# A change to a kernel

A Trainium2 kernel in Tile. Each change is traced through the code before it is run; then its result is given, and at the end why.

## The inputs

The reference program's inputs, by name, type and shape:

~~~text
L0_attn_x: float32 [4, 1024, 128]
L0_attn_W_in: float32 [128, 512]
L0_attn_conv_w: float32 [256, 4]
L0_attn_conv_b: float32 [256]
L0_attn_W_xproj: float32 [256, 40]
L0_attn_W_dt: float32 [8, 256]
L0_attn_b_dt: float32 [256]
L0_attn_A_log: float32 [256, 16]
L0_attn_D: float32 [256]
L0_attn_W_out: float32 [256, 128]
L0_ffn_wg: float32 [128, 8]
L0_ffn_w1: float32 [8, 128, 512]
L0_ffn_b1: float32 [8, 512]
L0_ffn_w2: float32 [8, 512, 128]
L0_ffn_b2: float32 [8, 128]
L1_attn_Wq: float32 [128, 128]
L1_attn_Wk: float32 [128, 128]
L1_attn_Wv: float32 [128, 128]
L1_attn_Wo: float32 [128, 128]
L1_attn_Wf1: float32 [128, 8]
L1_attn_Wf2: float32 [8, 128]
L1_attn_Wg1: float32 [128, 8]
L1_attn_Wg2: float32 [8, 128]
L1_attn_norm_weight: float32 [128]
L1_ffn_phi_w: float32 [2048, 128]
L1_ffn_phi_b: float32 [2048]
L1_ffn_expert_w: float32 [64, 128, 128]
L1_ffn_expert_b: float32 [64, 128]
~~~

## The kernel

This version passes the check below. Parts that the changes do not touch are left out, as marked.

~~~python
from contextlib import ExitStack
import concourse.bass as bass
import concourse.tile as tile
from concourse import mybir
from concourse._compat import with_exitstack
from concourse.masks import make_identity, make_upper_triangular
F32 = mybir.dt.float32
I32 = mybir.dt.int32
BF16 = mybir.dt.bfloat16
AF = mybir.ActivationFunctionType
ALU = mybir.AluOpType
AX = mybir.AxisListType
PSUM = bass.MemoryType.PSUM
DRAM = bass.MemoryType.DRAM
P = 128
B, S, D = 4, 1024, 128
T = B * S
NT = T // P
EPS = 1e-5
E, K, H, CAP = 8, 2, 512, 1024
NHC = H // P
NSLOT = E * CAP
NSB = NSLOT // P
DI, DS, DC, DR = 256, 16, 4, 8
NC = DI // P
XO = (0, 32, 64)
POOL_STATES = frozenset(n for n in range(DS) if n * 6 % DS >= 6)
NE, PS = 64, 32
NS = NE * PS
NSC = NS // P
NH, HD = 16, 8
GO = 32
ENGINES = {
# ... lines 34 to 36 left out
COLS = {}
# ... lines 38 to 48 left out
NCOLS = _n
@with_exitstack
def macaron_kernel(ctx: ExitStack, tc: tile.TileContext, a: dict, out: bass.AP):
    nc = tc.nc
    const = ctx.enter_context(tc.tile_pool(name="const", bufs=1))
    small = ctx.enter_context(tc.tile_pool(name="small", bufs=2))
    dram = ctx.enter_context(tc.tile_pool(name="dram", bufs=1, space=DRAM))
    x = const.tile([P, NT, D], F32, name="x")
# ... lines 57 to 59 left out
    def load(name, shape, pool=const, eng=nc.scalar):
        t = pool.tile(shape, F32, name=name, tag=name)
        eng.dma_start(out=t, in_=a[name])
        return t
    cols = load("cols", [P, NCOLS])
    wg = load("wg", [D, E])
    ident = const.tile([P, P], F32, name="ident")
    make_identity(nc, ident)
    eps_t = const.tile([P, 1], F32, name="eps_t")
    nc.gpsimd.memset(eps_t, EPS)
    half_t = const.tile([P, 1], F32, name="half_t")
    nc.gpsimd.memset(half_t, -0.5)
    y2_d = dram.tile([K * T + NSLOT, D], F32, name="y2_d")
    zero = const.tile([P, 512], F32, name="zero")
# ... lines 74 to 80 left out
    def ln_begin(tag):
        return (
            const.tile([P, NT, 2], F32, name=f"mv{tag}"),
            const.tile([P, NT], F32, name=f"rstd{tag}"),
            const.tile([P, NT], F32, name=f"nmr{tag}"),
        )
    def ln_sums(ln, j0, n=4):
        for j in range(j0, j0 + n):
            st = small.tile([P, 6], F32, name="st", bufs=4)
            nc.vector.bn_stats(st, x[:, j, :])
            nc.vector.bn_aggr(ln[0][:, j, :], st)
    def ln_eps(ln, j0, n=4):
        nc.vector.tensor_scalar(
            ln[1][:, j0 : j0 + n], ln[0][:, j0 : j0 + n, 1], EPS, None, ALU.add
        )
    def ln_stats(ln, j0, n=4):
        ln_sums(ln, j0, n)
        ln_eps(ln, j0, n)
    def ln_pow(ln, j0, n=4):
        js = slice(j0, j0 + n)
        nc.gpsimd.tensor_tensor(
            ln[1][:, js], ln[1][:, js], half_t.to_broadcast([P, n]), ALU.pow
        )
    def ln_minus(ln, j0, n=4):
        mv, rstd, nmr = ln
        js = slice(j0, j0 + n)
        nc.vector.scalar_tensor_tensor(
            nmr[:, js], mv[:, js, 0], -1.0, rstd[:, js], ALU.mult, ALU.mult
        )
    def ln_root(ln, j0, n=4):
        ln_pow(ln, j0, n)
        ln_minus(ln, j0, n)
    def ln_group(ln, j0):
        ln_stats(ln, j0)
        ln_root(ln, j0)
    def ln_apply(dst, j, ln):
        _, rstd, nmr = ln
        nc.scalar.activation(
            dst, x[:, j, :], AF.Identity, bias=nmr[:, j : j + 1], scale=rstd[:, j : j + 1]
        )
    def moe_layer(w1, w2, b2, tag, ln, gate):
        xn_d = dram.tile([T, D], F32, name=f"xn_d{tag}")
        with ExitStack() as s:
            rp = s.enter_context(tc.tile_pool(name=f"route{tag}", bufs=1))
            src = rp.tile([P, NSB], I32, name="src")
            dest = rp.tile([P, NSB], I32, name="dest")
            with ExitStack() as s1:
                tp = s1.enter_context(tc.tile_pool(name=f"rtmp{tag}", bufs=1))
                wk = s1.enter_context(tc.tile_pool(name=f"rwork{tag}", bufs=4))
                ps = s1.enter_context(tc.tile_pool(name=f"rps{tag}", bufs=2, space=PSUM))
                ps1 = s1.enter_context(tc.tile_pool(name=f"rps1{tag}", bufs=1, space=PSUM))
                def iota(name, shape, pattern, base=0, mult=0, dtype=F32):
                    t = tp.tile(shape, dtype, name=name)
                    nc.gpsimd.iota(
                        t, pattern, base=base, channel_multiplier=mult,
                        allow_small_or_imprecise_dtypes=True,
                    )
                    return t
                tri_f = tp.tile([P, P], F32, name="tri_f")
                make_upper_triangular(nc, tri_f, val=1.0, diag=False)
                tri = tp.tile([P, P], BF16, name="tri")
                nc.gpsimd.tensor_copy(tri, tri_f)
                colp = ps1.tile([P, P], F32, name="colp")
                ones = tp.tile([P, P], BF16, name="ones")
# ... lines 145 to 150 left out
                keep = tp.tile([P, E, K * NT], F32, name="keep")
                nc.gpsimd.memset(keep, 1.0)
                nc.gpsimd.memset(keep[:, :, 0:1], 0.0)
                mask = tp.tile([P, E, 1 + K * NT], BF16, name="mask")
# ... lines 155 to 158 left out
                m = tp.tile([P, K, NT], F32, name="m")
                t1 = tp.tile([P, NT], F32, name="t1")
                end = tp.tile([P, K, NT], F32, name="end")
                sc = tp.tile([P, NT, E], F32, name="sc")
                eq = tp.tile([P, NT, E], F32, name="eq")
                xn_v = xn_d.rearrange("(j p) d -> p j d", p=P)
                def top_two(lg, js, w):
                    bc = [P, w, E]
                    rev_b = rev.unsqueeze(1).to_broadcast(bc)
# ... lines 168 to 188 left out
                for j in range(0, NT, 4):
                    if j % 8 == 0:
                        lg = ps.tile([P, 8, E], F32, name="lg")
                    xn = wk.tile([P, 4, D], F32, name="xn")
                    pt = ps.tile([P, 4, P], F32, name="pt")
# ... lines 194 to 197 left out
                    xT = wk.tile([P, 4, P], F32, name="xT")
# ... lines 199 to 205 left out
                C = K * NT
                tot = ps1.tile([P, E * C], F32, name="tot")
                nc.tensor.matmul(tot, ones, mask[:, :, 0:C], start=True, stop=True)
                pre = ps1.tile([P, E * C], F32, name="pre")
                nc.tensor.matmul(pre, tri, mask[:, :, 1:], start=True, stop=True)
                pos = tp.tile([P, E * C], F32, name="pos")
# ... lines 212 to 217 left out
                slot = tp.tile([P, C], F32, name="slot")
# ... lines 219 to 222 left out
                full = tp.tile([P, C], F32, name="full")
                nc.vector.tensor_tensor(full, slot, end_f, ALU.is_ge)
                slot_i = tp.tile([P, C], I32, name="slot_i")
# ... lines 226 to 228 left out
                hl_i = tp.tile([P, 2, C], I32, name="hl_i")
                nc.vector.tensor_scalar(hl_i[:, 0, :], slot_i, P - 1, None, ALU.bitwise_and)
                nc.vector.tensor_scalar(hl_i[:, 1, :], slot_i, 7, None, ALU.logical_shift_right)
                hl = tp.tile([P, 2, C], BF16, name="hl")
                nc.vector.tensor_copy(hl, hl_i)
                inv = ps1.tile([P, 2, NSB], F32, name="inv")
                W = 8
                for c0 in range(0, C, W):
                    cs = slice(c0, c0 + W)
                    lo = wk.tile([P, W, P], BF16, name="lo")
# ... lines 239 to 243 left out
                    hi = wk.tile(hb, BF16, name="hi")
# ... lines 245 to 248 left out
                    hv = wk.tile([P, W, 2, NSB], BF16, name="hv")
# ... lines 250 to 258 left out
                none = tp.tile([P, NSB], F32, name="none")
                nc.vector.tensor_scalar(none, inv[:, 1, :], 0.0, None, ALU.is_equal)
                nc.vector.tensor_tensor(none, none, spare, ALU.mult)
                row = tp.tile([P, NSB], F32, name="row")
# ... lines 263 to 268 left out
                d = tp.tile([P, NT], F32, name="d")
                nc.gpsimd.tensor_tensor(d, m[:, 1, :], m[:, 0, :], ALU.subtract)
                nc.scalar.activation(d, d, AF.Exp)
                g1 = tp.tile([P, NT], F32, name="g1")
# ... lines 273 to 278 left out
            with ExitStack() as s1:
                gp = s1.enter_context(tc.tile_pool(name=f"gath{tag}", bufs=20))
                wk = s1.enter_context(tc.tile_pool(name=f"ework{tag}", bufs=3))
                ps = s1.enter_context(tc.tile_pool(name=f"eps{tag}", bufs=2, space=PSUM))
                psh = s1.enter_context(tc.tile_pool(name=f"epsh{tag}", bufs=4, space=PSUM))
                NBLK = NSB // 4
                gs, dTs, hTs, eos = {}, {}, {}, {}
                spacer = wk.tile([P, 1], F32, name="spacer")
                def gather(c):
                    gs[c] = gp.tile([P, D], F32, name="g")
                    nc.gpsimd.indirect_dma_start(
                        out=gs[c], out_offset=None, in_=xn_d,
                        in_offset=bass.IndirectOffsetOnAxis(ap=src[:, c : c + 1], axis=0),
                    )
                def scatter(c):
                    d = nc.gpsimd.indirect_dma_start(
                        out=y2_d,
                        out_offset=bass.IndirectOffsetOnAxis(ap=dest[:, c : c + 1], axis=0),
                        in_=eos[c // 4][:, c % 4, :], in_offset=None,
                    )
                    tc.declare_no_dep(d.ins, group=f"rows{tag}", reason="rows of their own")
                    tc.add_to_no_dep_group(f"rows{tag}", d.ins)
                def turn(blk):
                    pt = ps.tile([P, 4, P], F32, name="pt")
                    for i in range(4):
                        nc.tensor.transpose(pt[:, i, :], gs.pop(blk * 4 + i), ident)
                    dTs[blk] = wk.tile([P, 4 * P], F32, name="dT")
                    nc.vector.tensor_copy(dTs[blk], pt.rearrange("p i q -> p (i q)"))
                def hidden(blk):
                    e = blk * 4 * P // CAP
                    dT = dTs.pop(blk)
                    hT = hTs[blk] = wk.tile([P, NHC, 4 * P], F32, name="hT")
                    for hc in range(NHC):
                        ph = psh.tile([P, 4 * P], F32, name="ph")
# ... lines 313 to 319 left out
                def output(blk):
                    e = blk * 4 * P // CAP
                    hT = hTs.pop(blk)
                    po = ps.tile([P, 4, D], F32, name="po")
# ... lines 324 to 329 left out
                    eos[blk] = wk.tile([P, 4, D], F32, name="eo", bufs=4)
# ... lines 331 to 333 left out
                AHEAD = 4
# ... lines 335 to 355 left out
    def combine(yp, gate, ln, n=2):
        y_v = y2_d[: K * T, :].rearrange("(k j p) d -> p k j d", k=K, p=P)
        ys = {}
        def bring(j):
            if j < NT:
                y = ys[j] = yp.tile([P, K, 4, D], F32, name="y")
                for k in range(K):
                    nc.sync.dma_start(out=y[:, k, :, :], in_=y_v[:, k, j : j + 4, :])
        def second(j, i):
            nc.vector.scalar_tensor_tensor(
                ys[j][:, 1, i, :], ys[j][:, 1, i, :], gate[:, 1, j + i : j + i + 1],
                x[:, j + i, :], ALU.mult, ALU.add,
            )
        def pieces(j):
            y = ys[j]
            for i in range(4):
                nc.scalar.activation(
                    y[:, 0, i, :], y[:, 0, i, :], AF.Copy,
                    scale=gate[:, 0, j + i : j + i + 1],
                )
            second(j, 0)
            second(j, 1)
            yield
            second(j, 2)
            second(j, 3)
            yield
            nc.vector.tensor_tensor(
                x[:, j : j + 4, :], y[:, 0, :, :], y[:, 1, :, :], ALU.add
            )
            yield
            ln_sums(ln, j, 2)
            yield
            ln_sums(ln, j + 2, 2)
            ln_eps(ln, j)
            yield
            ln_pow(ln, j)
            yield
            del ys[j]
            bring(j + 4 * n)
            yield
            ln_minus(ln, j)
            yield
        return bring, pieces
    def run(pieces):
        for _ in pieces:
            pass
    def mamba_layer(ln, ln_next, first):
        HB = 512
        NJ = HB // P
        bc_d = dram.tile([B, 2, 2, DS, HB], F32, name="bc_d")
        with ExitStack() as s:
            wp = s.enter_context(tc.tile_pool(name="mw", bufs=1))
            xp = s.enter_context(tc.tile_pool(name="mx", bufs=2))
            bp = s.enter_context(tc.tile_pool(name="mb", bufs=2))
            tp = s.enter_context(tc.tile_pool(name="mtmp", bufs=2))
            wk = s.enter_context(tc.tile_pool(name="mwork", bufs=4))
            ps = s.enter_context(tc.tile_pool(name="mps", bufs=1, space=PSUM))
            psb = s.enter_context(tc.tile_pool(name="mpsb", bufs=1, space=PSUM))
            psa = s.enter_context(tc.tile_pool(name="mpsa", bufs=4, space=PSUM))
            psy = s.enter_context(tc.tile_pool(name="mpsy", bufs=1, space=PSUM))
# ... lines 416 to 419 left out
            cw = wp.tile([P, DC, DI], F32, name="cw")
# ... lines 421 to 425 left out
            def col(name, c):
                i = COLS[name].start + c
                return cols[:, i : i + 1]
            A = wp.tile([P, NC * DS], F32, name="A")
            nc.scalar.activation(A, cols[:, COLS["A_log"]], AF.Exp)
            nc.vector.tensor_scalar(A, A, -1.0, None, ALU.mult)
            dg = wp.tile([P, NC, P], F32, name="dg")
            for c in range(NC):
                nc.vector.tensor_scalar(dg[:, c, :], ident, col("D", c), None, ALU.mult)
            xTs = [wp.tile([P, DC - 1 + S], F32, name=f"xT{i}") for i in range(2)]
            for t in xTs:
                nc.gpsimd.memset(t[:, 0 : DC - 1], 0.0)
            def prologue(b, h, r, ps=ps, tag="mm"):
# ... lines 439 to 442 left out
                for i in range(NJ):
                    g = b * (S // P) + h * NJ + i
                    xn = wk.tile([P, D], F32, name="xn")
# ... lines 446 to 449 left out
                pt = ps.tile([P, NJ, P], F32, name="pt", tag=tag)
# ... lines 451 to 455 left out
                zs = bp.tile([P, NC, HB], F32, name="zs", bufs=3)
                uc = bp.tile([P, NC, HB], F32, name="uc")
                pu = None
                for q in range(2 * NC + 1):
# ... lines 460 to 467 left out
                    if q < 2 * NC:
                        pu = ps.tile([P, HB], F32, name="pu", tag=tag)
# ... lines 470 to 485 left out
                dbc = r["dbc"] = bp.tile([XO[2] + DS, HB], F32, name="dbc")
                pp = ps.tile([P, HB], F32, name="pp", tag=tag)
# ... lines 488 to 499 left out
                delta = bp.tile([P, HB, NC], F32, name="delta")
                du = bp.tile([P, HB, NC], F32, name="du")
                e = tp.tile([P, HB, NC], F32, name="e")
                pd = None
                for c in range(NC + 1):
# ... lines 505 to 511 left out
                    if c < NC:
                        pd = ps.tile([P, HB], F32, name="pd", tag=tag)
# ... lines 514 to 519 left out
                w = tp.tile([P, HB, NC], F32, name="w")
                nc.scalar.activation(w, e, AF.Identity, bias=one_t)
                yield
                l = tp.tile([P, HB, NC], F32, name="l")
# ... lines 524 to 534 left out
            one_t = wp.tile([P, 1], F32, name="one_t")
            nc.gpsimd.memset(one_t, 1.0)
            NG = 4
            carry = {}
            def fetch(r, n):
                b, h = r["b"], r["h"]
                if n % NG == 0:
                    r["C", n // NG] = wk.tile([P, NG, HB], F32, name="Cs", bufs=3)
# ... lines 543 to 546 left out
                if n in POOL_STATES:
                    r["B", n] = wk.tile([P, HB], F32, name="Bs")
# ... lines 549 to 551 left out
                else:
                    r["B", n] = psb.tile([P, HB], F32, name="pb")
# ... lines 554 to 559 left out
            def feed(r, n):
                eng = nc.gpsimd if n in POOL_STATES else nc.vector
                dBu = r["dBu", n] = wk.tile([P, HB, NC], F32, name="dBu")
                eng.tensor_tensor(
                    dBu, r["du"], r.pop(("B", n)).unsqueeze(2).to_broadcast([P, HB, NC]),
                    ALU.mult,
                )
            def decay(r, n):
                for c in range(NC):
                    dA = r["dA", n, c] = psa.tile([P, HB], F32, name="dA")
                    nc.scalar.activation(
                        dA, r["delta"][:, :, c], AF.Exp,
                        scale=A[:, c * DS + n : c * DS + n + 1],
                    )
            def scan(r, n):
                b, h = r["b"], r["h"]
                dBu = r.pop(("dBu", n))
                hst = r["h", n] = wk.tile([P, HB, NC], F32, name="hst")
                for c in range(NC):
                    nc.vector.tensor_tensor_scan(
                        hst[:, :, c], r.pop(("dA", n, c)), dBu[:, :, c],
                        0.0 if h == 0 else carry[b][:, c, n : n + 1],
                        ALU.mult, ALU.add,
                    )
            def keep(r, n):
                b = r["b"]
                if r["h"] == 0:
                    if n == 0:
                        carry[b] = xp.tile([P, NC, DS], F32, name="carry")
                    nc.scalar.copy(carry[b][:, :, n], r["h", n][:, HB - 1, :])
            def times_c(r, n):
                hc = r["hc", n] = wk.tile([P, HB, NC], F32, name="hc", bufs=3)
                Cs = r["C", n // NG][:, n % NG, :]
                nc.gpsimd.tensor_tensor(
                    hc, r.pop(("h", n)), Cs.unsqueeze(2).to_broadcast([P, HB, NC]), ALU.mult
                )
            def sums(r, n):
                if n == 0:
                    r["py"] = psy.tile([P, NC, HB], F32, name="py")
# ... lines 599 to 608 left out
            def epilogue(r):
                zs = r["zs"]
                nc.vector.tensor_tensor(zs, zs, r["py"], ALU.mult)
                yield
                yield
                po = ps.tile([P, NJ, D], F32, name="po", tag="mm")
                for i in range(NJ):
                    for c in range(NC):
                        nc.tensor.matmul(
                            po[:, i, :], zs[:, c, i * P : (i + 1) * P], w_out[:, c, :],
                            start=(c == 0), stop=(c == NC - 1),
                        )
                yield
                jj = r["b"] * (S // P) + r["h"] * NJ
                nc.vector.tensor_tensor(
                    x[:, jj : jj + NJ, :], x[:, jj : jj + NJ, :], po, ALU.add
                )
                yield
                ln_stats(ln_next, jj, NJ)
                yield
# ... lines 629 to 631 left out
            def at(f, k):
                if 0 <= k < len(units):
                    f(rs[units[k][0]], units[k][1])
            with tc.manual_schedule(engines=ENGINES):
# ... lines 636 to 650 left out
                LEAD = 5
                ahead, old, behind = (iter(()) for _ in range(3))
                for k in range(-LEAD, len(units) + 7):
# ... lines 654 to 656 left out
                    if k < 0:
                        next(ahead, None)
                        continue
                    if k > DS and k % DS == 2:
                        behind = epilogue(rs[k // DS - 1])
                    next(behind, None)
                    at(fetch, k + 3)
                    at(scan, k)
                    at(keep, k)
# ... lines 666 to 668 left out
                    at(sums, k - 2)
                    next(old, None)
                    next(ahead, None)
    MAX_B = 8.0
    MAX_N2 = 2.0
    def soft_weights(pool):
        phiN = load("phiT", [D, NS], pool)
        pbc = pool.tile([P, NSC], F32, name="pbc")
        flag = pool.tile([1, 1], I32, name="flag")
        with (
            tc.tile_pool(name="fold", bufs=2) as wk,
            tc.tile_pool(name="foldp", bufs=2, space=PSUM) as ps,
        ):
            pb = wk.tile([NSC, P], F32, name="pb", bufs=1)
            nc.scalar.dma_start(out=pb, in_=a["phib"].rearrange("(c p) -> c p", p=P))
            ones = wk.tile([P, P], F32, name="ones", bufs=1)
            nc.gpsimd.memset(ones, 1.0)
            n2 = wk.tile([P, NS // 512], F32, name="n2", bufs=1)
            for q in range(NS // 512):
                qs = slice(q * 512, (q + 1) * 512)
                sq = wk.tile([P, 512], F32, name="sq")
                nc.scalar.activation(sq, phiN[:, qs], AF.Square)
                pn = ps.tile([P, 512], F32, name="pn")
                nc.tensor.matmul(pn, ones, sq, start=True, stop=True)
                nc.vector.tensor_reduce(n2[:, q : q + 1], pn, AX.X, ALU.max)
                pr = ps.tile([P, 512], F32, name="pr")
# ... lines 695 to 699 left out
            pt = ps.tile([P, 512], F32, name="pt", tag="pn")
            nc.tensor.transpose(pt[:, :NSC], pb, ident[:NSC, :NSC])
            nc.scalar.copy(pbc, pt[:, :NSC])
            ab = wk.tile([P, 1], F32, name="ab", bufs=1)
# ... lines 704 to 707 left out
            pc = ps.tile([P, 512], F32, name="pc", tag="pr")
            nc.tensor.matmul(pc[:, 0:1], ones, ab, start=True, stop=True)
            nm = wk.tile([P, 1], F32, name="nm", bufs=1)
# ... lines 711 to 715 left out
            pb_d = dram.tile([1, NS], F32, name="pb_d")
# ... lines 717 to 719 left out
    def expert_weights(pool):
        ew = load("ew", [D, NE, D], pool)
        eb = pool.tile([P, NSC, D], F32, name="eb")
        for g in range(4):
            nc.scalar.dma_start(
                out=eb[g * PS : (g + 1) * PS, :, :].rearrange("p c d -> p (c d)"),
                in_=a["eb"][g].partition_broadcast(PS),
            )
        return ew, eb
    def group_sum(pool):
        smod = pool.tile([P, 4, PS], F32, name="smod")
        sm0 = pool.tile([P, PS], F32, name="sm0")
        nc.vector.tensor_reduce(
            sm0, ident.rearrange("p (g s) -> p s g", s=PS), AX.X, ALU.add
        )
        nc.vector.tensor_copy(smod, sm0.unsqueeze(1).to_broadcast([P, 4, PS]))
        return smod
    def soft_bounded(phiN, phiM, pbc, ew, eb, tag, ln, first=None, after=None, last=False):
        TB = 512
        HS = NS // 2
        NG = HS // PS
        NK = 2 * NT
        NQ = NS // 512
        CS = NSC // 2
        NB = T // TB
        out_v = out.rearrange("b (j p) d -> p (b j) d", p=P)
        with ExitStack() as s:
            sp = s.enter_context(tc.tile_pool(name=f"soft{tag}", bufs=1))
            xnp = s.enter_context(tc.tile_pool(name=f"sxn{tag}", bufs=3))
            ep = s.enter_context(tc.tile_pool(name=f"sep{tag}", bufs=3))
            dp = s.enter_context(tc.tile_pool(name=f"sdp{tag}", bufs=4))
            lp = s.enter_context(tc.tile_pool(name=f"slp{tag}", bufs=14))
            wk = s.enter_context(tc.tile_pool(name=f"swk{tag}", bufs=4))
            psl = s.enter_context(tc.tile_pool(name=f"spl{tag}", bufs=2, space=PSUM))
            psm = s.enter_context(tc.tile_pool(name=f"spm{tag}", bufs=4, space=PSUM))
            xT = sp.tile([P, T], F32, name="xT")
            nc.gpsimd.memset(xT[96:P, :], 1.0)
            yt = sp.tile([P, NSC, D], F32, name="yt")
            nmh = sp.tile([P, NT, 2], F32, name="nmh")
            nm = sp.tile([P, NT], F32, name="nm")
            nm_d = dram.tile([1, T], F32, name=f"nm_d{tag}")
            smod = group_sum(sp)
            xns, pts, ls, exs, sms, dms, px = {}, {}, {}, {}, {}, {}, {}
            def norm(j):
                g, i = divmod(j, 4)
                if i == 0:
                    xns[g] = xnp.tile([P, 4, D], F32, name="xn")
                ln_apply(xns[g][:, i, :], j, ln)
            def turn(g):
                pts[g] = psl.tile([P, HS], F32, name="pt", tag="l")
                for i in range(4):
                    nc.tensor.transpose(
                        pts[g][:, i * P : (i + 1) * P], xns[g][:, i, :], ident
                    )
            def take(g):
                nc.scalar.copy(
                    xT[: D - 1, g * TB : (g + 1) * TB], pts.pop(g)[: D - 1, :TB]
                )
            def logits(k):
                j, hf = divmod(k, 2)
                l = ls[k] = psl.tile([P, HS], F32, name="l", tag="l")
                for q in range(2):
                    o = hf * HS + q * 512
                    nc.tensor.matmul(
                        l[:, q * 512 : (q + 1) * 512], xT[:, j * P : (j + 1) * P],
                        phiN[:, o : o + 512], start=True, stop=True,
                    )
                nc.vector.tensor_reduce(nmh[:, j, hf : hf + 1], l, AX.X, ALU.min)
            def expo(k):
                j, hf = divmod(k, 2)
                exs[k] = ep.tile([P, NG, PS], F32, name="ex", tag="e")
                nc.scalar.activation(
                    exs[k].rearrange("p n s -> p (n s)"), ls.pop(k), AF.Exp,
                    bias=nmh[:, j, hf : hf + 1], scale=-1.0,
                )
            def total(k):
                sm = sms[k] = wk.tile([P, NG], F32, name="sm")
                nc.vector.tensor_reduce(sm, exs[k], AX.X, ALU.add)
                nc.vector.reciprocal(sm, sm)
            def weigh(k):
                dms[k] = dp.tile([P, NG, PS], F32, name="dm", tag="d")
                nc.gpsimd.tensor_tensor(
                    dms[k], exs.pop(k), sms.pop(k).unsqueeze(2).to_broadcast([P, NG, PS]),
                    ALU.mult,
                )
            def spread(k):
                j, hf = divmod(k, 2)
                dmf = dms.pop(k).rearrange("p n s -> p (n s)")
                for q in range(2):
                    if j == 0:
                        px[hf * 2 + q] = psm.tile([P, 512], F32, name="px", tag="m")
                    nc.tensor.matmul(
                        px[hf * 2 + q], xns[j // 4][:, j % 4, :],
                        dmf[:, q * 512 : (q + 1) * 512],
                        start=(j == 0), stop=(j == NT - 1),
                    )
            def maxima(j0, n):
                js = slice(j0, j0 + n)
                nc.vector.tensor_reduce(nm[:, js], nmh[:, js, :], AX.X, ALU.min)
                pt = psl.tile([P, HS], F32, name="pt", tag="l")
                nc.tensor.transpose(pt[:n, :P], nm[:, js], ident)
                mr = wk.tile([NT, P], F32, name="mr", bufs=2)
                nc.scalar.copy(mr[:n, :], pt[:n, :P])
                ts = slice(j0 * P, (j0 + n) * P)
                nc.sync.dma_start(
                    out=nm_d[:, ts].rearrange("o (j p) -> (o j) p", p=P), in_=mr[:n, :]
                )
                nc.sync.dma_start(out=xT[D - 1 : D, ts], in_=nm_d[:, ts])
            mids = [{} for _ in range(NQ)]
            def mid_a(q):
                r = mids[q]
                xs = ep.tile([P, 4, P], F32, name="xs", tag="e")
# ... lines 832 to 835 left out
                pt = r["pt"] = psm.tile([P, 4, P], F32, name="pt", tag="m")
                for i in range(4):
                    nc.tensor.transpose(pt[:, i, :], xs[:, i, :], ident)
                mv = wk.tile([P, 4, 2], F32, name="smv")
                for i in range(4):
                    st = small.tile([P, 6], F32, name="st", bufs=4)
                    nc.vector.bn_stats(st, pt[:, i, :])
                    nc.vector.bn_aggr(mv[:, i, :], st)
                rs = r["rs"] = wk.tile([P, 4], F32, name="srs")
                nc.vector.tensor_scalar(rs, mv[:, :, 1], EPS, None, ALU.add)
                nc.gpsimd.tensor_tensor(rs, rs, half_t.to_broadcast([P, 4]), ALU.pow)
                nr = r["nr"] = wk.tile([P, 4], F32, name="snr")
                nc.vector.scalar_tensor_tensor(nr, mv[:, :, 0], -1.0, rs, ALU.mult, ALU.mult)
            def mid_b(q):
                r = mids[q]
                th = dp.tile([P, 4, P], F32, name="th", tag="d")
# ... lines 852 to 856 left out
                pt = psm.tile([P, 4, P], F32, name="pt", tag="m")
                for i in range(4):
                    nc.tensor.transpose(pt[:, i, :], th[:, i, :], ident)
                r["xq"] = dp.tile([P, 4 * P], F32, name="xq", tag="d")
                nc.vector.tensor_copy(r["xq"], pt.rearrange("p i q -> p (i q)"))
            def mid_c(q):
                c = q * 4
                pe = psm.tile([P, 4, D], F32, name="pe", tag="m")
# ... lines 865 to 875 left out
            def clogits(u):
                t, c = divmod(u, CS)
                pl = pls[u] = psl.tile([P, 2, TB], F32, name="pl", tag="l")
                for i in range(2):
                    nc.tensor.matmul(
                        pl[:, i, :], phiM[:, (2 * c + i) * P : (2 * c + i + 1) * P],
                        xT[:, t * TB : (t + 1) * TB], start=True, stop=True,
                    )
            def cexpo(u):
                t, c = divmod(u, CS)
                pl = pls.pop(u)
                L = Ls[u] = lp.tile([P, 2, TB], F32, name="L")
# ... lines 888 to 892 left out
                if c == 1:
                    accs[t] = ep.tile([P, 2, TB], F32, name="acc", tag="e")
# ... lines 895 to 897 left out
                if c == CS - 1:
                    acc = accs[t]
                    accs[t] = dp.tile([P, TB], F32, name="acc1", tag="d")
                    nc.gpsimd.tensor_tensor(accs[t], acc[:, 0, :], acc[:, 1, :], ALU.add)
            def denom(t):
                pd = psm.tile([P, TB], F32, name="pd", tag="m")
                nc.tensor.matmul(
                    pd, smod.rearrange("p g s -> p (g s)"), accs.pop(t), start=True, stop=True
                )
                rds[t] = psm.tile([P, TB], F32, name="rd", tag="m")
                nc.vector.reciprocal(rds[t], pd)
            def cweigh(u):
                t = u // CS
                nc.vector.tensor_tensor(
                    Ls[u], Ls[u], rds[t].unsqueeze(1).to_broadcast([P, 2, TB]), ALU.mult
                )
            def mix(u):
                t, c = divmod(u, CS)
                if c == 0:
                    pys[t] = psm.tile([P, TB], F32, name="py", tag="m")
                L = Ls.pop(u)
# ... lines 919 to 923 left out
                if c == CS - 1:
                    yTs[t] = dp.tile([P, TB], F32, name="yT", tag="d")
                    nc.scalar.copy(yTs[t], pys.pop(t))
            def finish(t):
                po = psm.tile([P, 4, P], F32, name="po", tag="m")
                yT = yTs.pop(t)
                for i in range(4):
                    nc.tensor.transpose(po[:, i, :], yT[:, i * P : (i + 1) * P], ident)
                x4 = x[:, t * 4 : t * 4 + 4, :]
                nc.vector.scalar_tensor_tensor(x4, po, 0.5, x4, ALU.mult, ALU.add)
                if after:
                    after(t * 4)
                if last:
                    nc.sync.dma_start(out=out_v[:, t * 4 : t * 4 + 4, :], in_=x4)
            LAG = 3
            SEAM = 3
            WL, XL = 10, 12
            with tc.manual_schedule(engines=ENGINES):
                if first:
                    bring, pieces = first
                    bring(0)
                    bring(4)
                    run(pieces(0))
                for i in range(4):
                    norm(i)
                turn(0)
                take(0)
                others = iter(())
                if first:
                    run(pieces(4))
                    others = (_ for j in range(8, NT, 4) for _ in pieces(j))
                for k in range(NK + CS * NB + XL + 3):
                    next(others, None)
                    if k < NK:
                        logits(k)
# ... lines 959 to 993 left out
    def soft_layer(phiT, ew, eb, tag, ln, after=None, last=False):
        with ExitStack() as s:
            sp = s.enter_context(tc.tile_pool(name=f"soft{tag}", bufs=1))
            xT = sp.tile([P, T], F32, name="xT")
            nc.gpsimd.memset(xT[96:P, :], 1.0)
            yt = sp.tile([P, NSC, D], F32, name="yt")
            mp = sp.tile([P, NT, PS], F32, name="mp")
            smod = group_sum(sp)
            with ExitStack() as s1:
                mid = s1.enter_context(tc.tile_pool(name=f"smid{tag}", bufs=1))
                xs = mid.tile([P, NS], F32, name="xs")
                with ExitStack() as s2:
                    d1 = s2.enter_context(tc.tile_pool(name=f"sd{tag}", bufs=3))
                    xnp = s2.enter_context(tc.tile_pool(name=f"sxn{tag}", bufs=3))
                    psx = s2.enter_context(
                        tc.tile_pool(name=f"spsx{tag}", bufs=1, space=PSUM)
                    )
                    ps = s2.enter_context(
                        tc.tile_pool(name=f"sps{tag}", bufs=2, space=PSUM)
                    )
                    px = psx.tile([P, NS], F32, name="px")
                    HS = NS // 2
                    NG = HS // PS
                    bc = [P, NG, PS]
                    for j0 in range(0, NT, 4):
                        xn = xnp.tile([P, 4, D], F32, name="xn")
                        pt = ps.tile([P, HS], F32, name="pt", tag="l")
# ... lines 1021 to 1029 left out
                        for i in range(4):
                            j = j0 + i
                            mh = d1.tile([P, 2, PS], F32, name="mh")
                            for hf in range(2):
                                l = ps.tile([P, HS], F32, name="l", tag="l")
# ... lines 1035 to 1042 left out
                                mx = d1.tile([P, NG], F32, name="mx")
                                nc.vector.tensor_reduce(mx, l3, AX.X, ALU.max)
                                ex = d1.tile([P, NG, PS], F32, name="ex")
# ... lines 1046 to 1052 left out
                                tr = d1.tile([P, NG, PS // 2], F32, name="tr")
# ... lines 1054 to 1059 left out
                                sm = d1.tile([P, NG], F32, name="sm")
                                nc.vector.tensor_reduce(sm, tr[:, :, :w], AX.X, ALU.add)
                                nc.vector.reciprocal(sm, sm)
                                dm = d1.tile([P, NG, PS], F32, name="dm")
# ... lines 1064 to 1082 left out
                ps = s1.enter_context(tc.tile_pool(name=f"smps{tag}", bufs=2, space=PSUM))
                xt = mid.tile([P, NSC, D], F32, name="xt")
                smv = mid.tile([P, NSC, 2], F32, name="smv")
                for c in range(0, NSC, 4):
                    pt = ps.tile([P, 4, P], F32, name="pt")
# ... lines 1088 to 1092 left out
                    for i in range(4):
                        st = small.tile([P, 6], F32, name="st", bufs=4)
                        nc.vector.bn_stats(st, xt[:, c + i, :])
                        nc.vector.bn_aggr(smv[:, c + i, :], st)
                srs = mid.tile([P, NSC], F32, name="srs")
                nc.scalar.activation(srs, smv[:, :, 1], AF.Sqrt, bias=eps_t)
                nc.vector.reciprocal(srs, srs)
                for c in range(0, NSC, 4):
                    pt = ps.tile([P, 4, P], F32, name="pt")
# ... lines 1102 to 1110 left out
                    xq = mid.tile([P, 4 * P], F32, name="xq", bufs=2)
                    nc.vector.tensor_copy(xq, pt.rearrange("p i q -> p (i q)"))
                    pe = ps.tile([P, 4, D], F32, name="pe")
# ... lines 1114 to 1123 left out
            with ExitStack() as s1:
                lp = s1.enter_context(tc.tile_pool(name=f"sl{tag}", bufs=2))
                wk = s1.enter_context(tc.tile_pool(name=f"swk{tag}", bufs=2))
                psl = s1.enter_context(tc.tile_pool(name=f"spl{tag}", bufs=2, space=PSUM))
                psm = s1.enter_context(tc.tile_pool(name=f"spm{tag}", bufs=2, space=PSUM))
                psy = s1.enter_context(tc.tile_pool(name=f"spy{tag}", bufs=2, space=PSUM))
                TB = 512
                out_v = out.rearrange("b (j p) d -> p (b j) d", p=P)
                def logits(t):
                    ts = slice(t * TB, (t + 1) * TB)
                    mr = wk.tile([P, 4, 4, PS], F32, name="mr")
# ... lines 1135 to 1137 left out
                    pm = psm.tile([P, TB], F32, name="pm", tag="m")
# ... lines 1139 to 1144 left out
                    mb = wk.tile([P, TB], F32, name="mb")
                    nc.scalar.copy(mb, pm)
                    L = lp.tile([P, NSC, TB], F32, name="L")
                    acc = wk.tile([P, 2, TB], F32, name="acc")
                    for c in range(0, NSC, 2):
                        pl = psl.tile([P, 2, TB], F32, name="pl")
# ... lines 1151 to 1165 left out
                def mix(t, L, acc):
                    pd = psm.tile([P, TB], F32, name="pd", tag="m")
# ... lines 1168 to 1172 left out
                    rd = psm.tile([P, TB], F32, name="rd", tag="m")
                    nc.vector.reciprocal(rd, pd)
                    py = psy.tile([P, TB], F32, name="py")
# ... lines 1176 to 1185 left out
                    yT = wk.tile([P, TB], F32, name="yT")
                    nc.scalar.copy(yT, py)
                    po = psy.tile([P, 4, P], F32, name="po", tag="py")
# ... lines 1189 to 1203 left out
    def gla_layer(ln, ln_next):
        with ExitStack() as s:
            wp = s.enter_context(tc.tile_pool(name="gw", bufs=1))
            bp = s.enter_context(tc.tile_pool(name="gb", bufs=2))
            wk = s.enter_context(tc.tile_pool(name="gwork", bufs=2))
            ps = s.enter_context(tc.tile_pool(name="gps", bufs=2, space=PSUM))
            psv = s.enter_context(tc.tile_pool(name="gpsv", bufs=2, space=PSUM))
            pso = s.enter_context(tc.tile_pool(name="gpso", bufs=2, space=PSUM))
# ... lines 1212 to 1215 left out
            blk = wp.tile([P, NH, HD], F32, name="blk")
# ... lines 1217 to 1225 left out
            sel = wp.tile([P, 2, 2, NH], F32, name="sel")
# ... lines 1227 to 1229 left out
            bsrc = wp.tile([P, 2, HD // 2, 2, NH], F32, name="bsrc")
# ... lines 1231 to 1236 left out
            spread_w = wp.tile([P, 2, P], F32, name="spread_w")
            ph = ps.tile([P, 4, P], F32, name="ph", tag="mm")
# ... lines 1239 to 1243 left out
            hsel = wp.tile([P, 32], F32, name="hsel")
# ... lines 1245 to 1248 left out
            hq = wp.tile([P, 4, 4, 32], F32, name="hq")
            nc.gpsimd.memset(hq, 0.0)
            hback = wp.tile([P, 4, P], F32, name="hback")
            ph = ps.tile([P, 4, P], F32, name="ph", tag="mm")
# ... lines 1253 to 1259 left out
            HB = 512
            NJ = HB // P
            NV = 2
            steps = [(p, i) for p in range(2) for i in range(0, HD // 2, NV)]
            halves = [(b, h) for b in range(B) for h in range(2)]
            NU = len(steps)
            rs = [{} for _ in halves]
            sts, qss, pvs = {}, {}, {}
            def prologue(u):
                r = rs[u]
                j0 = u * NJ
                pt = ps.tile([P, NJ, P], F32, name="pt", tag="mm")
                for i in range(NJ):
                    g = j0 + i
                    xn = wk.tile([P, D], F32, name="xn", bufs=4)
                    ln_apply(xn, g, ln)
                    nc.tensor.transpose(pt[:, i, :], xn, ident)
                xT = bp.tile([P, HB], F32, name="xT")
                nc.scalar.copy(xT, pt.rearrange("p i q -> p (i q)"))
                yield
                qkv = r["qkv"] = bp.tile([P, 3, HB], F32, name="qkv")
                for i in range(2):
                    pq = ps.tile([P, HB], F32, name="pq", tag="mm")
# ... lines 1283 to 1285 left out
                pq = ps.tile([P, HB], F32, name="pq", tag="mm")
                nc.tensor.matmul(pq, wqkv[:, 2, :], xT, start=True, stop=True)
                nc.scalar.copy(qkv[:, 2, :], pq)
                p1 = ps.tile([P, HB], F32, name="p1", tag="mm")
                nc.tensor.matmul(p1[: GO + HD, :], wfg1, xT, start=True, stop=True)
                lr = bp.tile([GO + HD, HB], F32, name="lr")
                nc.scalar.copy(lr, p1[: GO + HD, :])
                yield
                fg = r["fg"] = bp.tile([P, 2, HB], F32, name="fg", bufs=3)
                for i, o in enumerate((0, GO)):
                    p2 = ps.tile([P, HB], F32, name="p2", tag="mm")
# ... lines 1297 to 1301 left out
            def spread(k):
                p, i0 = steps[k % NU]
                pvs[k] = psv.tile([P, NV, HB], F32, name="pv")
                for i in range(NV):
                    qd = slice((i0 + i) * 32, (i0 + i + 1) * 32)
                    nc.tensor.matmul(
                        pvs[k][:, i, :], spread_w[qd, p, :], rs[k // NU]["qkv"][qd, 2, :],
                        start=True, stop=True,
                    )
            def times_k(k):
                nc.vector.tensor_tensor(
                    pvs[k], pvs[k],
                    rs[k // NU]["qkv"][:, 1, :].unsqueeze(1).to_broadcast([P, NV, HB]),
                    ALU.mult,
                )
            def scan(k):
                r = rs[k // NU]
                kv = pvs.pop(k)
                st = sts[k] = wk.tile([P, NV, HB], F32, name="st", bufs=NU + 2)
                for i in range(NV):
                    nc.vector.tensor_tensor_scan(
                        st[:, i, :], r["fg"][:, 0, :], kv[:, i, :],
                        0.0 if halves[k // NU][1] == 0 else sts[k - NU][:, i, HB - 1 : HB],
                        ALU.mult, ALU.add,
                    )
            def times_q(k):
                qss[k] = wk.tile([P, NV, HB], F32, name="qs", bufs=3)
                nc.gpsimd.tensor_tensor(
                    qss[k], sts[k],
                    rs[k // NU]["qkv"][:, 0, :].unsqueeze(1).to_broadcast([P, NV, HB]),
                    ALU.mult,
                )
            def sums(k):
                r = rs[k // NU]
                p, i0 = steps[k % NU]
                if k % NU == 0:
                    r["po"] = pso.tile([P, HB], F32, name="po")
                qs = qss.pop(k)
                for i in range(NV):
                    nc.tensor.matmul(
                        r["po"][(i0 + i) * 32 : (i0 + i + 1) * 32, :],
                        sel[:, p, :, :].rearrange("e r h -> e (r h)"), qs[:, i, :],
                        start=(p == 0), stop=(p == 1),
                    )
            def epilogue(u):
                r = rs[u]
                og = wk.tile([P, HB], F32, name="og")
                nc.vector.scalar_tensor_tensor(
                    og, r["po"], HD ** -0.5, r["fg"][:, 1, :], ALU.mult, ALU.mult
                )
                sq = wk.tile([P, HB], F32, name="sq")
                nc.scalar.activation(sq, og, AF.Square)
                pm = ps.tile([P, P], F32, name="pm", tag="mm")
                for i in range(4):
                    nc.tensor.matmul(
                        pm[i * 32 : (i + 1) * 32, :], hsel, sq[:, i * P : (i + 1) * P],
                        start=True, stop=True,
                    )
                rn = wk.tile([P, P], F32, name="rn")
                nc.scalar.activation(rn, pm, AF.Sqrt, bias=eps_t, scale=1.0 / HD)
                yield
                nc.vector.reciprocal(rn, rn)
                pr = ps.tile([P, HB], F32, name="pr", tag="mm")
                for i in range(4):
                    nc.tensor.matmul(
                        pr[:, i * P : (i + 1) * P], hback[:, i, :], rn, start=True, stop=True
                    )
                yield
                nc.vector.scalar_tensor_tensor(og, og, nw, pr, ALU.mult, ALU.mult)
                py = ps.tile([P, NJ, D], F32, name="py", tag="mm")
                for i in range(NJ):
                    nc.tensor.matmul(
                        py[:, i, :], og[:, i * P : (i + 1) * P], wo, start=True, stop=True
                    )
                yield
                nc.vector.tensor_tensor(
                    x[:, u * NJ : (u + 1) * NJ, :], x[:, u * NJ : (u + 1) * NJ, :], py, ALU.add
                )
                ln_stats(ln_next, u * NJ)
                yield
            NK = NU * len(halves)
# ... lines 1383 to 1404 left out
    def moe(tag, ln, gate):
        with ExitStack() as s:
            wpool = s.enter_context(tc.tile_pool(name=f"moew{tag}", bufs=1))
            w1 = load("w1", [D, E, H], wpool, nc.sync)
            w2 = load("w2", [P, E, NHC, D], wpool, nc.sync)
            b2 = wpool.tile([P, E, D], F32, name="b2")
            nc.sync.dma_start(
                out=b2.rearrange("p e d -> p (e d)"), in_=a["b2"].partition_broadcast(P)
            )
            moe_layer(w1, w2, b2, tag, ln, gate)
    lns = [ln_begin(i) for i in range(6)]
    gates = [const.tile([P, K, NT], F32, name=f"gate{i}") for i in range(2)]
# ... lines 1417 to 1419 left out
    spool = ctx.enter_context(tc.tile_pool(name="softw", bufs=1, side="right"))
    phiN, pbc, flag = soft_weights(spool)
    with tc.tile_pool(name="ya", bufs=4) as yp:
        mamba_layer(lns[1], lns[2], combine(yp, gates[0], lns[1], 4))
    spool2 = ctx.enter_context(tc.tile_pool(name="softw2", bufs=1, side="right"))
    ew, eb = expert_weights(spool2)
    phiM = spool2.tile([D, NS], F32, name="phiM")
    nc.scalar.copy(phiM, phiN)
    mone = spool2.tile([1, 512], F32, name="mone")
    nc.vector.memset(mone, -1.0)
    nc.sync.dma_start(
        out=phiM[D - 1 : D, :].rearrange("o (r c) -> o r c", c=512),
        in_=mone.unsqueeze(1).to_broadcast([1, NS // 512, 512]),
    )
    for j in range(0, NT, 16):
        ln_root(lns[2], j, 16)
    moe("b", lns[2], gates[1])
    def behind_soft(soft):
        gla_layer(lns[4], lns[5])
        for j in range(0, NT, 16):
            ln_root(lns[5], j, 16)
        soft("b", lns[5], last=True)
    def after(j):
        ln_group(lns[4], j)
    bounded = nc.values_load(flag, min_val=0, max_val=1)
    with tc.If(bounded > 0) as cmp:
        def soft(*a_, **k_):
            soft_bounded(phiN, phiM, pbc, ew, eb, *a_, **k_)
        with tc.tile_pool(name="yb", bufs=2) as yp:
            soft("a", lns[3], combine(yp, gates[1], lns[3]), after)
        behind_soft(soft)
    with cmp.Else():
        def soft(*a_, **k_):
            soft_layer(phiN, ew, eb, *a_, **k_)
        nc.scalar.activation(phiN, phiN, AF.Copy, scale=-1.0)
        with tc.tile_pool(name="yc", bufs=2) as yp:
            bring, pieces = combine(yp, gates[1], lns[3])
            bring(0)
            bring(4)
# ... lines 1459 to 1462 left out
def kernel(**inputs):
# ... lines 1464 to 1468 left out
    def per_partition(v):
        v = v.reshape((-1, P) + v.shape[1:])
        return np.moveaxis(v, 1, 0).reshape(P, -1)
    def vh(v, axis=0):
        v = np.moveaxis(v, axis, 0)
        v = v.reshape((NH, HD) + v.shape[1:]).swapaxes(0, 1).reshape(v.shape)
        return np.moveaxis(v, 0, axis)
# ... lines 1476 to 1515 left out
    args = {
        n[3:]: nc.dram_tensor(
# ... lines 1518 to 1521 left out
    out = nc.dram_tensor("out", (B, S, D), F32, kind="ExternalOutput").ap()
# ... lines 1523 to 1527 left out
~~~

## The check

Each version is built for the chip and then run in the instruction-level simulator with its race detector on. The run must end, and the outputs must be finite and agree with the reference within bounds. A version can fail by a data race, a semaphore race, a deadlock, NaN or inf, wrong values, a read of memory that it has not written, or a refusal by the build. The simulator fills memory that was never written with NaN and refuses most reads of bytes that still belong to an earlier tile. Tile gives a tile its slot at its first write; tiles of one tag take their slots in the order in which the code first writes them, while other ready work may be reordered; a deadlock over slots is found when the kernel is built.

## Change 1, to the kernel above

~~~diff
--- before.py
+++ after.py
@@ -113,6 +113,41 @@
     def ln_group(ln, j0):
         ln_stats(ln, j0)
         ln_root(ln, j0)
+    def ln_stats_act(ln, j0, n=4):
+        mv, rstd, nmr = ln
+        js = slice(j0, j0 + n)
+        junk = small.tile([P, D], F32, name="junk")
+        for j in range(j0, j0 + n):
+            nc.scalar.activation(junk, x[:, j, :], AF.Copy, accum_out=mv[:, j, 0:1])
+        nc.scalar.activation(nmr[:, js], mv[:, js, 0], AF.Copy, scale=-1.0 / D)
+        for j in range(j0, j0 + n):
+            nc.scalar.activation(
+                junk, x[:, j, :], AF.Square, bias=nmr[:, j : j + 1], accum_out=mv[:, j, 1:2]
+            )
+        nc.scalar.activation(
+            rstd[:, js], mv[:, js, 1], AF.Identity, bias=eps_t, scale=1.0 / D
+        )
+    def ln_root_pool(ln, j0, n=4):
+        _, rstd, nmr = ln
+        js = slice(j0, j0 + n)
+        nc.gpsimd.tensor_tensor(
+            rstd[:, js], rstd[:, js], half_t.to_broadcast([P, n]), ALU.pow
+        )
+        nc.gpsimd.tensor_tensor(nmr[:, js], nmr[:, js], rstd[:, js], ALU.mult)
+    def ln_pieces(ln, j):
+        yield
+        ln_sums(ln, j, 2)
+        yield
+        ln_sums(ln, j + 2, 2)
+        ln_eps(ln, j)
+        yield
+        ln_pow(ln, j)
+        yield
+        yield
+        ln_minus(ln, j)
+        yield
+        yield
+        yield
     def ln_apply(dst, j, ln):
         _, rstd, nmr = ln
         nc.scalar.activation(
@@ -624,7 +659,7 @@
                     x[:, jj : jj + NJ, :], x[:, jj : jj + NJ, :], po, ALU.add
                 )
                 yield
-                ln_stats(ln_next, jj, NJ)
+                ln_stats_act(ln_next, jj, NJ)
                 yield
             halves = [(b, h) for b in range(B) for h in range(2)]
             rs = [{} for _ in halves]
@@ -659,9 +694,9 @@
                         continue
                     if k > DS and k % DS == 2:
                         behind = epilogue(rs[k // DS - 1])
-                    next(behind, None)
                     at(fetch, k + 3)
                     at(scan, k)
+                    next(behind, None)
                     at(keep, k)
                     at(decay, k + 2)
                     at(times_c, k - 1)
@@ -734,7 +769,7 @@
         )
         nc.vector.tensor_copy(smod, sm0.unsqueeze(1).to_broadcast([P, 4, PS]))
         return smod
-    def soft_bounded(phiN, phiM, pbc, ew, eb, tag, ln, first=None, after=None, last=False):
+    def soft_bounded(phiN, phiM, pbc, ew, eb, tag, ln, first=None, rest=None, after=None, last=False):
         TB = 512
         HS = NS // 2
         NG = HS // PS
@@ -948,10 +983,11 @@
                     norm(i)
                 turn(0)
                 take(0)
-                others = iter(())
                 if first:
                     run(pieces(4))
-                    others = (_ for j in range(8, NT, 4) for _ in pieces(j))
+                else:
+                    pieces = rest
+                others = (_ for j in range(8, NT, 4) for _ in pieces(j))
                 for k in range(NK + CS * NB + XL + 3):
                     next(others, None)
                     if k < NK:
@@ -1377,7 +1413,8 @@
                 nc.vector.tensor_tensor(
                     x[:, u * NJ : (u + 1) * NJ, :], x[:, u * NJ : (u + 1) * NJ, :], py, ALU.add
                 )
-                ln_stats(ln_next, u * NJ)
+                if u < 2:
+                    ln_stats(ln_next, u * NJ)
                 yield
             NK = NU * len(halves)
             with tc.manual_schedule(engines=ENGINES):
@@ -1432,13 +1469,12 @@
         in_=mone.unsqueeze(1).to_broadcast([1, NS // 512, 512]),
     )
     for j in range(0, NT, 16):
-        ln_root(lns[2], j, 16)
+        ln_root_pool(lns[2], j, 16)
     moe("b", lns[2], gates[1])
     def behind_soft(soft):
         gla_layer(lns[4], lns[5])
-        for j in range(0, NT, 16):
-            ln_root(lns[5], j, 16)
-        soft("b", lns[5], last=True)
+        ln_root(lns[5], 0, 8)
+        soft("b", lns[5], rest=lambda j: ln_pieces(lns[5], j), last=True)
     def after(j):
         ln_group(lns[4], j)
     bounded = nc.values_load(flag, min_val=0, max_val=1)
@@ -1446,10 +1482,14 @@
         def soft(*a_, **k_):
             soft_bounded(phiN, phiM, pbc, ew, eb, *a_, **k_)
         with tc.tile_pool(name="yb", bufs=2) as yp:
-            soft("a", lns[3], combine(yp, gates[1], lns[3]), after)
+            soft("a", lns[3], combine(yp, gates[1], lns[3]), after=after)
         behind_soft(soft)
     with cmp.Else():
         def soft(*a_, **k_):
+            rest = k_.pop("rest", None)
+            if rest:
+                for j in range(8, NT, 4):
+                    run(rest(j))
             soft_layer(phiN, ew, eb, *a_, **k_)
         nc.scalar.activation(phiN, phiN, AF.Copy, scale=-1.0)
         with tc.tile_pool(name="yc", bufs=2) as yp:
~~~

### Trace

1. Hunks in order.
 - New `ln_stats_act`: ScalarE statistics through a tile `junk` [P, 128] F32 from `small` (bufs=2), filling mv, nmr and rstd.
 - New `ln_root_pool`: two GpSimd ops on rstd and nmr.
 - New generator `ln_pieces`: 8 yields.
 - Mamba `epilogue`: `ln_stats` becomes `ln_stats_act`.
 - Mamba loop: `next(behind, None)` moves below `fetch` and `scan`.
 - `soft_bounded`: gains `rest`, and `others` is built in both cases.
 - `gla_layer`: statistics only for `u < 2`.
 - Callers: `ln_root_pool(lns[2], ...)`, `ln_root(lns[5], 0, 8)`, `after=after`, and a `rest` pop in the Else form.

2. Arithmetic of `ln_stats_act`. The Copy with `accum_out=mv[:, j, 0:1]` gives the sum of 128 values. Copy with `scale=-1.0 / D` turns it into minus the mean in `nmr`. Square with `bias=nmr[:, j : j + 1]` gives (x − mean)², whose accumulator output is 128 times the variance. Identity with `scale=1.0 / D, bias=eps_t` gives variance + 1e-5. `ln_root_pool` then forms rstd = (…)^-0.5 and nmr = −mean·rstd, which is what `ln_pow` and `ln_minus` give. mv[…,1] no longer holds the variance itself, but `ln_apply` takes only rstd and nmr. The values agree.

3. Operand rules. The Trainium skill's ScalarE page gives out = func(scale·in + bias), with an accumulator output and [P,1] bias operands. All operands here are F32 in SBUF. GpSimd touches only SBUF in `ln_root_pool`. `eps_t` is written in `const` by memset near the start. Does the accumulator add to old bytes of mv, which start as NaN? The ScalarE tables page describes it as a sum of the results along the free dimension, so mv is an output, not a seed.

4. Same-engine hazards. The Copy reads mv that the previous activations wrote, and Square reads nmr as bias just after; a stale read would be possible with no wait. These are ordinary tile accesses, and Tile draws the RAW and WAW edges, including accumulator outputs as written operands. `junk` is rewritten 8 times by one engine and read by none. Closed by tracked accesses.

5. Coverage of lns[2]. `jj = r["b"]*8 + r["h"]*4`: with 4 batches and 2 halves, jj = 0, 4, …, 28, each with NJ = 4, so all 32 columns of nmr and rstd are written. `ln_root_pool` at j = 0 and 16 with n = 16 covers all 32. `half_t.to_broadcast([P, 16])` has the same form as before.

6. Move of `next(behind, None)`. At k = 18, `behind = epilogue(rs[0])`. Its first piece reads `py`, whose pool `psy` has one slot. The next `py` is first written by `at(sums, 16)` in the same trip, still below the moved line. So the multiply still precedes the reuse in code order.
 Trips 18 to 22 carry: multiply, nothing, `po` matmuls, x add, statistics. `po` shares the single-slot tag "mm" with the prologue, driven by `next(ahead, None)` at the end of the trip. The order of `behind` against `ahead` is unchanged.

7. Could the move close a cycle across engines? VectorE now does scan(18) before the multiply by `py`. scan(18) needs dA from `decay`, issued at trip 16, and dBu from feed. The feed call is left out among lines 666-668, but it lay below scan already, so scan's dBu came from an earlier trip. `fetch` uses `psb` and `wk`, not tag "mm"; scan uses `psa` and `wk`. Neither needs a slot that the epilogue piece frees. The parts of `fetch` left out are not guessed at. No cycle in the printed lines.

8. Space, since `junk` adds 2·512 = 1024 bytes for the whole kernel. Mamba scope, in bytes:
 - const and st: x 16384, zero 2048, ident 512, lns 3072, gates 512, small ones about 224 → 22752, plus cols (4 × NCOLS, left out).
 - right side: about 8288; `ya`: 4·4096 = 16384.
 - bp: 12288 + 8192 + 4096 + 8192 + 8192 = 40960; tp: 24576; carry: 256.
 - wk: 2048 + 24576 + 8192 + 16384 + 16384 + 12288 = 79872.
 - wp printed: 4096 + 128 + 1024 + 8256 + 32 = 13536, plus weight loads left out.
 The printed part is 206624 against about 212992 usable (208 KiB on the SBUF page). That leaves 6368 for the left-out loads and cols before `junk`, and 5344 after. The left-out sizes cannot be formed, so this margin is real but unproven.

9. Space in `soft_bounded` "a": const and st 22752; right 8288 + 51200; `yb` 8192; soft: sp 25600, xnp 6144, ep 12288, dp 16384, lp 57344, wk about 1920. Sum 210112, leaving 2880 before cols and 1856 after `junk`. Cols would have to exceed about 460 columns to overflow, apart from unseen const tiles. Its printed slices (A_log 32 columns, D 2 columns) do not suggest that size. It fits on the printed lines.

10. `others` and lns[5]. gla now writes statistics for u = 0, 1, columns 0–7, and `ln_root(lns[5], 0, 8)` finishes them. `norm(0..3)` reads columns 0–3, already written. For j = 8, `ln_pieces` runs: trip 0 nothing, trips 1 and 2 sums, then eps, trip 3 pow, trip 4 nothing, trip 5 minus, trips 6 and 7 nothing. The eight steps match `combine`'s eight yields, whose minus lies at the eighth step. So group 8 is ready at k = 5 where layer "a" has it at k = 7. The last group, j = 28, is the sixth: trips 40–47, minus at 45. The norm calls are in lines 959–993, left out, but the same loop serves both layers and the new pieces are never later.

11. Does `finish` change x before those sums? `finish` follows combine units, after NK = 64 logits trips, and the pieces end at trip 47. The statistics read x after gla's adds. In layer "a", `first` binds `pieces`; in "b" `pieces = rest`; the generator sees a bound name in both.

12. Else form. `rest` is popped, run for j = 8…28 before `soft_layer`, and not passed on. Layer "a" there has no `rest`, so `pop` yields None. `after=after` meets the keyword in `soft_bounded`; `soft_layer` keeps its signature.

13. Weighing: no race, unwritten read or wrong value follows from the printed lines. The remaining exposure is the 1 KiB of `junk` in the mamba scope, a possible refusal for space. The riskiest new access is Square's `bias=nmr[:, j : j + 1]` straight after nmr's write on ScalarE, closed by the preceding `nc.scalar.activation(nmr[:, js], ...)`, which Tile orders. The forecast is a pass.

Verdict before the run: it passes the check (chance of passing: 77 in 100).

### Result

The version passed the check. It also gave the right result on a Trainium2 chip.

## Why change 1 passed

A near version read memory that it had not written, or went out of bounds:

~~~text
RuntimeError: Attempt to read data for sbuf tensor nmr4_103 (id: 27) accessed memory that's uninitialized
~~~

From that version to this one:

~~~diff
--- before.py
+++ after.py
@@ -1483,5 +1483,5 @@
             soft_bounded(phiN, phiM, pbc, ew, eb, *a_, **k_)
         with tc.tile_pool(name="yb", bufs=2) as yp:
-            soft("a", lns[3], combine(yp, gates[1], lns[3]), after)
+            soft("a", lns[3], combine(yp, gates[1], lns[3]), after=after)
         behind_soft(soft)
     with cmp.Else():
~~~

The easiest place to break was the call that feeds the fifth normalisation, `lns[4]`. The change inserts a parameter: `first=None, rest=None, after=None, last=False`. In the old signature the second optional position was `after`, so the old positional call worked. The passing version writes `after=after`, and the name still reaches `if after: after(t * 4)` in `finish`. That runs `ln_group(lns[4], j)` on each group of four columns, for t = 0 to 7, so all 32 columns of `rstd` and `nmr` are written before `gla_layer(lns[4], lns[5])` applies them.

The near version differs only in passing `after` by position. It then binds to `rest`, and `after` stays None. Since `first` is given, `else: pieces = rest` is not taken, so nothing complains while the kernel is traced. `ln_group(lns[4], ...)` does not run on this path, and the activation in `ln_apply` reads `bias=nmr[:, j : j + 1]`. The message names `nmr4_103`, the `nmr` of `ln_begin(4)`. It does not print the reader; `ln_apply` in the `gla_layer` prologue is the likely one.

The deciding rule is Python's positional binding, read from the code; the message confirms the unwritten read.

The trace in hindsight. Step 12 touched the deciding line, "`after=after` meets the keyword in `soft_bounded`", but did not ask what a positional `after` would bind to, nor follow it to `lns[4]`. Step 13 therefore named a less telling place, the `bias=nmr` of Square, as riskiest.



Step 7 on `feed`, and steps 10 and 11 on where `norm` and `finish` run, rested partly on left-out lines. Steps 8 and 9 could not form their totals. The pass settles the doubt over space in both scopes, and the build found no cycle from the reordering. The chip result was also right.

To carry over. When a change inserts an optional parameter before existing ones, re-bind each positional call by hand, and for a callback that lands in the wrong name, find which buffer it alone would have written.
